# A change to a kernel

A Trainium2 kernel in raw Bass. Each change is traced through the code before it is run; then its result is given, and at the end why.

## The inputs

From the reference program:

~~~python
kernel_name = 'mk_vit_tower_d1_tok_img1024_r4_4554fd'
~~~

The reference program's inputs, by name, type and shape:

~~~text
x: float32 [16, 5, 128, 128]
L0_tok_W: float32 [320, 256]
L0_tok_gamma: float32 [256]
L0_attn_Wq: float32 [256, 1024]
L0_attn_Wk: float32 [256, 1024]
L0_attn_Wv: float32 [256, 1024]
L0_attn_Wg: float32 [256, 1024]
L0_attn_Wa: float32 [256, 16]
L0_attn_ba: float32 [16]
L0_attn_Wo: float32 [1024, 256]
L0_attn_gn_w: float32 [1024]
L0_attn_gn_b: float32 [1024]
L0_ffn_w_router: float32 [256, 8]
L0_ffn_w1: float32 [8, 256, 1024]
L0_ffn_b1: float32 [8, 1024]
L0_ffn_w2: float32 [8, 1024, 256]
L0_ffn_b2: float32 [8, 256]
~~~

## The kernel

This version passes the check below. Parts that the changes do not touch are left out, as marked.

~~~python
from contextlib import ExitStack
import numpy as np
import concourse.bass as bass
from concourse import mybir
F32 = mybir.dt.float32
F32R = mybir.dt.float32r
I32 = mybir.dt.int32
U32 = mybir.dt.uint32
ALU = mybir.AluOpType
ACT = mybir.ActivationFunctionType
AX = mybir.AxisListType
P = 128
B = 16
S = 256
NS = S // P
C, PATCH, SIDE = 5, 8, 128
FEAT = C * PATCH * PATCH
KT = FEAT // P
KREM = FEAT - KT * P
E = 256
# ... lines 21 to 23 left out
NP = DI // P
# ... lines 25 to 30 left out
TP = 2 * NS
GC = NP // 2
RING = 4
EPS = 1e-5
# ... lines 35 to 44 left out
EW = E + 5
LW = S + P
SP2 = 2 * S
def vit_layer(nc, xT, w_tok, gamma, wq, wk, wv, wg, wa, ba, wo, gn_w, gn_b,
# ... lines 49 to 51 left out
    with ExitStack() as ctx:
        def sb(name, shape, dt=F32):
            return ctx.enter_context(nc.sbuf_tensor(name, shape, dt))
# ... lines 55 to 57 left out
        cum_d = nc.dram_tensor("cum_scratch", (NPR, 2, H, LW), F32).ap()
# ... lines 59 to 89 left out
        wt = sb("wt", [P, KT + 1, E])
# ... lines 91 to 96 left out
        mid_f = sb("mid_f", [P, max(4096, 2 * BS * (EW + E) + NGEL * BLK)])
# ... lines 98 to 100 left out
        yo = [mid_f[:, 2 * BS * EW + NGEL * BLK + i * BS * E:2 * BS * EW + NGEL * BLK + (i + 1) * BS * E].rearrange("p (s n) -> p s n", s=BS) for i in range(2)]
# ... lines 102 to 107 left out
        h1 = sb("h1", [P, NS, E])
        turned = sb("turned", [P, NS * E])
# ... lines 110 to 112 left out
        h2 = sb("h2", [P, TP, E])
        xn2 = sb("xn2", [P, TP, EW])
        cumT = sb("cumT", [TP * H, P])
        ccs = sb("ccs", [P, TP * H])
        ncum = [sb(f"ncum{i}", [P, TP, H]) for i in range(2)]
        zb = sb("zb", [P, TP * H])
        za = sb("za", [P, TP * H])
        zm = sb("zm", [P, TP * H])
        la = sb("la", [P, TP, H])
        st = sb("st", [P, NS, 3])
        rs = sb("rs", [P, NS])
        mhalf = sb("mhalf", [P, NP])
        st1 = sb("st1", [P, NS, 3])
        st1u = sb("st1u", [P, NS, 3])
        rs1 = sb("rs1", [P, 2, NS])
        eps0 = sb("eps0", [P, NS])
# ... lines 129 to 175 left out
        bank = [ctx.enter_context(nc.psum_tensor(f"bank{i}", [P, 512], F32)) for i in range(8)]
# ... lines 177 to 191 left out
        M = {n: sem(n) for n in names}
# ... lines 193 to 199 left out
        def have(eng, name, n):
            if n > 0:
                eng.wait_ge(M[name], n)
        def pair(n):
            return 0 <= n < NPR
# ... lines 205 to 208 left out
        def _(sp):
            sp.dma_start(wt[:, 0:KT, :], w_tok[0:KT * P, :].rearrange("(k p) n -> p k n", p=P)).then_inc(M["wt_in"], 16)
            sp.dma_start(wt[0:KREM, KT, :], w_tok[KT * P:FEAT, :]).then_inc(M["wt_in"], 16)
            def load_patches(n):
                have(sp, "tok_ps", n)
                image = xT[:, n * S:(n + 1) * S]
                sp.dma_start(xt[:, 0:KT, :], image[0:KT * P, :].rearrange("(k p) n -> p k n", p=P)).then_inc(M["xt_in"], 16)
                sp.dma_start(xt[0:KREM, KT, :], image[KT * P:FEAT, :]).then_inc(M["xt_in"], 16)
# ... lines 217 to 219 left out
            def store_cum(p):
                sp.wait_ge(M["ct_copied"], p + 1)
                for u in range(2):
                    for s, cols in ((0, 0), (1, P), (1, 2 * P)):
                        t = NS * u + s
                        sp.dma_start(cum_d[p, u, :, cols:cols + P], cumT[t * H:(t + 1) * H, :]).then_inc(M["cum_out"], 16)
            def load_decay(p, c, u):
# ... lines 227 to 229 left out
                rows = cum_d[p, u:u + 1, 2 * c:2 * c + 2, :].rearrange("a h n -> a (h n)")
                sp.dma_start(dec[n % RING].rearrange("p h n -> p (h n)"), rows.broadcast_to([P, 2 * LW])).then_inc(M[f"dec_in{n % RING}"], 16)
            def load_h(p):
                sp.wait_ge(M["h_out"], 32 * (p + 1))
                have(sp, "h2_out", 32 * p)
                have(sp, "b_xn", TP * p)
                sp.dma_start(h2[:, :, :].rearrange("p (a s) n -> p a (s n)", a=2),
                             h_d[2 * p:2 * p + 2, :, :].rearrange("a p n -> p a n")).then_inc(M["hb_in"], 16)
            def store_h2(p, u):
                sp.wait_ge(M["h2_done"], 2 * p + u + 1)
                sp.dma_start(out[2 * p + u, :, :].rearrange("(s p) n -> p s n", p=P), h2[:, NS * u:NS * u + NS, :]).then_inc(M["h2_out"], 16)
            load_patches(0)
            for dst, src in ((gammaB[:, :], gamma.rearrange("(a n) -> a n", a=1).broadcast_to([P, E])),
# ... lines 243 to 246 left out
            def load_weight(i):
                have(sp, "ws_lo", i - 2)
# ... lines 249 to 251 left out
            load_patches(1)
# ... lines 253 to 256 left out
            load_patches(2)
            store_h(1)
            load_weight(4)
            store_cum(0)
# ... lines 261 to 263 left out
            def ahead(p, c, u):
                if c + 2 < NP:
                    load_decay(p, c + 2, u)
                elif pair(p + 1):
# ... lines 268 to 284 stand in the diff
                    if c == 7:
                        load_h(p)
                    ahead(p, c, 1)
# ... lines 288 to 295 left out
            def load_b2(e, par):
                sp.dma_start(b2_sb[par][:, :], b2[bass.ds(e, 1), :].broadcast_to([P, E])).then_inc(M[f"b_in{par}"], 16)
# ... lines 298 to 349 left out
        def _(pool):
            pool.memset(mhalf[:, :], -0.5).then_inc(M["mh_done"], 1)
# ... lines 352 to 358 left out
            def decay_rows(p, c, u):
# ... lines 360 to 365 left out
            def embed_rsqrt(n):
                v = rs1[:, :, :].rearrange("p j s -> p (j s)")
                pool.wait_ge(M["s1_ve"], n + 1)
                pool.tensor_tensor(v, v, mhalf[:, 0:2 * NS], ALU.pow).then_inc(M["s1_rs"], 1)
            def group_rsqrt(g):
                v = gr[:, :, :].rearrange("p c u -> p (c u)")
                pool.wait_ge(M["gv_done"], g + 1)
                pool.tensor_tensor(v, v, mhalf[:, 0:2 * GC], ALU.pow).then_inc(M["gr_done"], 1)
            def row_rsqrt(n):
                pool.wait_ge(M["b_ve"], n + 1)
                pool.tensor_tensor(rs[:, :], rs[:, :], mhalf[:, 0:NS], ALU.pow).then_inc(M["b_rs"], 1)
            def scatter(p, u):
                pool.wait_ge(M["tail_done"], 2 * (p + 1))
                pool.wait_ge(M["wall_done"], p + 1)
                pool.wait_ge(M["slot_done"], p + 1)
                for j in range(NS * TOPK * u, NS * TOPK * (u + 1)):
# ... lines 382 to 404 stand in the diff
                pool.wait_ge(M["y_done"], YB * (i + 1))
                pool.wait_ge(M["wsel_done"], i + 1)
                plain(pool)
                for s in range(BS):
                    pool.tensor_scalar(yo[par][:, s, :], yo[par][:, s, :], wsel[par][:, s:s + 1], None, ALU.mult).then_inc(M["y_w"], 1)
# ... lines 410 to 413 left out
                for s in range(BS):
                    pool.indirect_dma_start(out=out_rows, out_offset=bass.IndirectOffsetOnAxis(ap=tok[par][:, s:s + 1], axis=0),
                                            in_=yo[par][:, s, :], in_offset=None, compute_op=ALU.add,
# ... lines 417 to 425 left out
        def _(act):
            def keep_xnT(n):
# ... lines 428 to 433 left out
            def softplus(p):
# ... lines 435 to 441 left out
            def xn_hi(p):
                act.wait_ge(M["s1_xnT"], 2 * (p + 1))
                have(act, "g_ps", NP * p)
                act.activation(xn_sp[0][:, :, :].rearrange("p k n -> p (k n)"), xs[:, :, :].rearrange("p k n -> p (k n)"), ACT.Copy).then_inc(M["xh_done"], 1)
            def scaled_h(n):
                act.wait_ge(M["s1_rs"], n + 1)
                act.wait_ge(M["s1_xn"], NS * (n + 1))
                for s in range(NS):
                    act.activation(h1[:, s, :], h1[:, s, :], ACT.Copy, scale=rs1[:, 0, s:s + 1]).then_inc(M["s1_h"], 1)
            def keep_cum(p):
                act.wait_ge(M["ct_ps"], p + 1)
                have(act, "cum_out", 96 * p)
                act.activation(cumT[:, :], bank[6][0:TP * H, 0:P], ACT.Copy).then_inc(M["ct_copied"], 1)
# ... lines 455 to 457 left out
            def tanh_q(p, c):
                act.wait_ge(M["q_ps"], NP * p + c + 1)
                have(act, "sk_done", NP * p + c)
                act.activation(tq[:, :], bank[0][:, :], ACT.Tanh, scale=0.5).then_inc(M["tq_done"], 1)
            def tanh_k(p, c):
                act.wait_ge(M["k_ps"], NP * p + c + 1)
                act.wait_ge(M["sq_done"], NP * p + c + 1)
                act.activation(tq[:, :], bank[1][:, :], ACT.Tanh, scale=0.5).then_inc(M["tk_done"], 1)
            def tanh_g(p, c):
                act.wait_ge(M["g_ps"], NP * p + c + 1)
                if p == 0 and c == GC:
                    act.wait_ge(M["ws_lo"], 5)
                have(act, "gate_done", 4 * (p - 1) + c // 2 + 1)
                act.activation(tg[:, c, :], bank[2][:, :], ACT.Tanh, scale=0.5).then_inc(M["tg_done"], 1)
            def keep_v(p, i, source):
                t, n = i % TP, i // TP
                act.wait_ge(M["v_ps"], 2 * TP * p + i + 1)
                have(act, "o_ps", 2 * NP * (p - 1) + (2 * GC if n == 0 else 2 * NP))
                act.activation(v_sb[:, t, n * 512:(n + 1) * 512], bank[source][:, :], ACT.Copy).then_inc(M["v_done"], 1)
            def decay(p, c, u):
# ... lines 478 to 484 left out
            def keep_o(p, c):
                act.wait_ge(M["o_ps"], 2 * NP * p + 2 * c + 2)
                have(act, "yl_done", 4 * (p - 1) + c // 2 + 1)
                act.activation(osb[:, c, :], bank[3][:, :], ACT.Copy).then_inc(M["o_done"], 1)
            def affined(p, g, j):
                act.wait_ge(M["gn_step"], 6 * (2 * p + g + 1))
                for i in range(2 * j, 2 * j + 2):
                    for u in range(2):
                        o = osb[:, GC * g + i, u * S:(u + 1) * S]
                        act.activation(o, o, ACT.Identity, scale=gsc[:, i, u:u + 1], bias=gbi[:, i, u:u + 1]).then_inc(M["yn_done"], 1)
            def y_hi(p, g, j):
                act.wait_ge(M["gate_done"], 4 * p + 2 * g + j + 1)
                have(act, "wo_ps", 2 * (2 * p + g))
                act.activation(y_sp[0][:, 2 * j:2 * j + 2, :], osb[:, GC * g + 2 * j:GC * g + 2 * j + 2, :], ACT.Copy).then_inc(M["yh_done"], 1)
            def keep_x2(n):
                act.wait_ge(M["x2_ps"], n + 1)
                have(act, "lg_ps", n)
                act.wait_ge(M["s1_tps"], min(2 * (n // 2 + 3), B))
                act.activation(xn2T[:, :, :].rearrange("p k n -> p (k n)"), bank[7][:, :], ACT.Copy).then_inc(M["x2_done"], 1)
            def top_exp(n):
                p, u = n // 2, n % 2
                act.wait_ge(M["ntop_done"], n + 1)
                have(act, "wall_done", p)
# ... lines 508 to 586 stand in the diff
                if c == 2:
                    weight_hi(1)
# ... lines 589 to 654 left out
        def _(pe):
            pe.wait_ge(M["wt_in"], 32)
            def tokens(n):
# ... lines 658 to 662 left out
                for s in range(NS):
                    for k in range(KT + 1):
                        rows = P if k < KT else KREM
# ... lines 666 to 675 left out
            def logits(p):
# ... lines 677 to 682 left out
            def cum(p):
                pe.wait_ge(M["sp_la"], p + 1)
                pe.matmul(bank[6][:, 0:TP * H], upper[:, :], la[:, :, :].rearrange("p t n -> p (t n)"), start=True, stop=False,
                          skip_group_check=True)
                pe.matmul(bank[6][:, 0:TP * H].rearrange("p (u s n) -> p u s n", u=2, s=NS)[:, :, 1, :], ones[:, :],
                          la[:, 0:TP:NS, :], start=False, stop=True, skip_group_check=True).then_inc(M["cum_ps"], 1)
# ... lines 689 to 692 left out
            def values(p, i, target, free, count):
# ... lines 694 to 707 left out
            def queries(p, c):
                if p == 0 and c == 0:
# ... lines 710 to 716 stand in the diff
                    pe.wait_ge(M["ws_lo"], 3)
                have(pe, "sk_done", NP * p + c)
                have(pe, "v_done", 2 * TP * p + {1: 4}.get(c, 0))
                project(1, 1, c, "k_ps")
            def gates(p, c):
# ... lines 722 to 728 stand in the diff
                pe.wait_ge(M["sq_done"], NP * p + c + 1)
                pe.wait_ge(M["sk_done"], NP * p + c + 1)
# ... lines 731 to 738 left out
            def weighted(p, c, u):
# ... lines 740 to 742 left out
                pe.wait_ge(M["v_done"], 2 * TP * p + (0 if c < GC else TP) + NS * (u + 1))
# ... lines 744 to 751 left out
                                   start=False, stop=True)
                mm.then_inc(M["o_ps"], 1)
# ... lines 754 to 765 stand in the diff
                if p == 0 and g == 0 and u == 0:
                    pe.wait_ge(M["ws_lo"], 5)
                have(pe, free, count)
                pe.wait_ge(M["yl_done"], 4 * p + 2 * g + 2)
                for j in range(GC):
                    for s in range(NS):
                        for q, (wp, yp) in enumerate(three(wo_sp, y_sp)):
                            mm = pe.matmul(bank[7][:, s * E:(s + 1) * E], yp[:, j, u * S + s * P:u * S + (s + 1) * P], wp[:, GC * g + j, :],
# ... lines 774 to 776 left out
            def turn2(n, free, count):
                u = n % 2
                have(pe, free, count)
                pe.wait_ge(M["b_xn"], NS * (n + 1))
                for k in range(EC):
                    for s in range(NS):
                        mm = pe.transpose(bank[7][:, k * S + s * P:k * S + (s + 1) * P], xn2[:, NS * u + s, k * P:(k + 1) * P], ident[:, :])
                mm.then_inc(M["x2_ps"], 1)
            def route(n):
# ... lines 786 to 791 left out
            def ranks(p, free, count):
# ... lines 793 to 795 left out
                pe.matmul(bank[7][:, 0:TP * X], strict[:, :], seen, start=True, stop=False, skip_group_check=True)
                for t in range(1, TP + 1):
# ... lines 798 to 887 stand in the diff
            for c in range(NP):
                step(-1, c)
# ... lines 890 to 913 left out
            def layer2(i, par, chunks):
# ... lines 915 to 917 left out
                for c in chunks:
                    pe.wait_ge(M["gl_done"], HC * i + c + 1)
                    for s in range(BS):
                        for j, (wp, gp) in enumerate(three(w2_sp[par], g_sp)):
                            mm = pe.matmul(bank[6 + s // 2][:, (s % 2) * E:(s % 2 + 1) * E], gp[:, c, s * P:(s + 1) * P], wp[:, c, :],
# ... lines 923 to 942 left out
        def _(dve):
            def embed(n):
                dve.wait_ge(M["tok_ps"], n + 1)
                have(dve, "h_out", 16 * n)
                rows = bank[6][:, :].rearrange("p (s n) -> p s n", s=NS)
                dve.bn_stats(st1[:, :, :].rearrange("p s k -> p (s k)"), rows.rearrange("p s n -> p n s")).then_inc(M["s1_st"], 1)
                dve.wait_ge(M["s1_st"], n + 1)
                for s in range(NS):
                    dve.scalar_tensor_tensor(out=h1[:, s, :], in0=rows[:, s, :], scalar=st1[:, s, 1:2], in1=gammaB[:, :],
                                             op0=ALU.subtract, op1=ALU.mult).then_inc(M["s1_u"], 1)
# ... lines 953 to 969 left out
            def decay_logits(p):
# ... lines 971 to 976 left out
            def log_decay(p):
# ... lines 978 to 982 left out
            def running_sums(p):
# ... lines 984 to 989 left out
            def xn_lo(p):
                dve.wait_ge(M["xh_done"], p + 1)
                dve.tensor_tensor(xn_sp[1][:, :, :].rearrange("p k n -> p (k n)"), xs[:, :, :].rearrange("p k n -> p (k n)"),
                                  f32(xn_sp[0][:, :, :].rearrange("p k n -> p (k n)")), ALU.subtract).then_inc(M["xl_done"], 1)
# ... lines 994 to 997 left out
            def silu_q(p, c):
# ... lines 999 to 1001 left out
                dve.scalar_tensor_tensor(out=q_s[c % 2][:, :], in0=tq[:, :], scalar=1.0, in1=bank[0][:, :],
                                         op0=ALU.add, op1=ALU.mult).then_inc(M["sq_done"], 1)
            def silu_k(p, c):
# ... lines 1005 to 1007 left out
                dve.scalar_tensor_tensor(out=k_s[c % 2][:, :], in0=tq[:, :], scalar=1.0, in1=bank[1][:, :],
                                         op0=ALU.add, op1=ALU.mult).then_inc(M["sk_done"], 1)
            def decayed(p, c, u):
# ... lines 1011 to 1013 left out
                for hh in range(2):
                    dve.wait_ge(M["s_ps"], 2 * n + hh + 1)
                    dve.tensor_tensor(att[hh][:, :], bank[4 + hh][:, 0:LW], dec[n % RING][:, hh, :], ALU.mult).then_inc(M["mult_done"], 1)
            def head_stats(p, c):
                dve.wait_ge(M["o_done"], NP * p + c + 1)
                dve.bn_stats(gst[:, c, :, :].rearrange("p u k -> p (u k)"), osb[:, c, :].rearrange("p (u n) -> p n u", u=2)).then_inc(M["gst_done"], 1)
            def spread(p, g):
# ... lines 1021 to 1026 left out
                dve.tensor_tensor(gd[:, :, :], gst[:, cs, :, 1], gm[:, :, :], ALU.subtract).then_inc(M["gn_step"], 1)
                dve.wait_ge(M["gn_step"], 6 * n + 2)
                have(dve, "gn2_ps", n)
                dve.tensor_tensor(gt[:, :, :], gd[:, :, :], gd[:, :, :], ALU.mult).then_inc(M["gn_step"], 1)
                dve.wait_ge(M["gn_step"], 6 * n + 3)
                dve.scalar_tensor_tensor(out=gt[:, :, :], in0=gst[:, cs, :, 2], scalar=1.0 / S, in1=gt[:, :, :],
                                         op0=ALU.mult, op1=ALU.add).then_inc(M["gt2_done"], 1)
            def affine(n):
                dve.wait_ge(M["gn2_ps"], n + 1)
                dve.tensor_scalar(gr[:, :, :].rearrange("p c u -> p (c u)"), bank[7][:, 0:2 * GC], 16 * EPS, None, ALU.add).then_inc(M["gv_done"], 1)
            def affine_steps(p, g):
# ... lines 1038 to 1041 left out
                dve.tensor_tensor(gsc[:, :, :], gr[:, :, :], w, ALU.mult).then_inc(M["gn_step"], 1)
                dve.wait_ge(M["gn_step"], 6 * n + 4)
                dve.tensor_tensor(gd[:, :, :], gm[:, :, :], gsc[:, :, :], ALU.mult).then_inc(M["gn_step"], 1)
                dve.wait_ge(M["gn_step"], 6 * n + 5)
                dve.tensor_tensor(gbi[:, :, :], b, gd[:, :, :], ALU.subtract).then_inc(M["gn_step"], 1)
            def gated(p, g, j):
                cs = slice(GC * g + 2 * j, GC * g + 2 * j + 2)
                dve.wait_ge(M["yn_done"], 4 * GC * p + 2 * GC * g + 4 * (j + 1))
                dve.wait_ge(M["tg_done"], NP * p + GC * g + 2 * j + 2)
                dve.scalar_tensor_tensor(out=osb[:, cs, :], in0=tg[:, cs, :], scalar=1.0, in1=osb[:, cs, :],
                                         op0=ALU.add, op1=ALU.mult).then_inc(M["gate_done"], 1)
            def y_lo(p, g, j):
                cs = slice(GC * g + 2 * j, GC * g + 2 * j + 2)
                dve.wait_ge(M["yh_done"], 4 * p + 2 * g + j + 1)
                dve.tensor_tensor(y_sp[1][:, 2 * j:2 * j + 2, :], osb[:, cs, :], f32(y_sp[0][:, 2 * j:2 * j + 2, :]), ALU.subtract).then_inc(M["yl_done"], 1)
            def first_half(p, u):
                dve.wait_ge(M["wo_ps"], 4 * p + u + 1)
                dve.wait_ge(M["hb_in"], 16 * (p + 1))
                h = h2[:, NS * u:NS * u + NS, :].rearrange("p s n -> p (s n)")
                dve.tensor_tensor(h, bank[7][:, :], h, ALU.add).then_inc(M["h2a_done"], 1)
            def residual(n):
                p, u = n // 2, n % 2
                dve.wait_ge(M["wo_ps"], 4 * p + 3 + u)
                dve.wait_ge(M["h2a_done"], n + 1)
                rows = h2[:, NS * u:NS * u + NS, :]
                h = rows.rearrange("p s n -> p (s n)")
                dve.tensor_tensor(h, bank[7][:, :], h, ALU.add).then_inc(M["h2_done"], 1)
                dve.wait_ge(M["h2_done"], n + 1)
                dve.bn_stats(st[:, :, :].rearrange("p s k -> p (s k)"), rows.rearrange("p s n -> p n s")).then_inc(M["b_st"], 1)
                dve.wait_ge(M["b_st"], n + 1)
                dve.tensor_scalar(rs[:, :], st[:, :, 2], 1.0 / E, EPS, ALU.mult, ALU.add).then_inc(M["b_ve"], 1)
            def normed(n):
                p, u = n // 2, n % 2
                dve.wait_ge(M["b_rs"], n + 1)
                have(dve, f"scat{u}", 16 * NS * TOPK * p)
                for s in range(NS):
                    dve.tensor_scalar(xn2[:, NS * u + s, 0:E], h2[:, NS * u + s, :], st[:, s, 1:2], rs[:, s:s + 1], ALU.subtract, ALU.mult).then_inc(M["b_xn"], 1)
            def keep_logits(n):
                u = n % 2
                dve.wait_ge(M["lg_ps"], n + 1)
                dve.tensor_copy(lg[:, NS * u:NS * u + NS, :].rearrange("p s n -> p (s n)"), bank[7][:, 0:NS * X]).then_inc(M["lg_done"], 1)
            def choose(n):
                p, u = n // 2, n % 2
                ts = range(NS * u, NS * u + NS)
                mine = slice(NS * u, NS * u + NS)
                dve.wait_ge(M["lg_done"], n + 1)
# ... lines 1088 to 1091 left out
                dve.tensor_scalar(ntop[:, mine, 0], top[:, mine, 0], -1.0, None, ALU.mult).then_inc(M["ntop_done"], 1)
# ... lines 1093 to 1096 left out
                if u == 1:
                    dve.tensor_copy(xn2[:, :, EX:EX + TOPK], topi[:, :, 0:TOPK]).then_inc(M["tail_done"], 1)
                    dve.tensor_copy(xn2[:, :, NUM], number[:, TP * p:TP * p + TP]).then_inc(M["tail_done"], 1)
# ... lines 1100 to 1103 left out
                if u == 1:
                    dve.wait_ge(M["pick_done"], TP * TOPK * (p + 1))
                    have(dve, "rk_ps", p)
                    dve.tensor_tensor(both[:, :, :], pick[:, :, 0, :], pick[:, :, 1, :], ALU.add).then_inc(M["both_done"], 1)
            def weigh(p):
                dve.wait_ge(M["tope_done"], TP * (p + 1))
                dve.reciprocal(trec[:, :, 0], tsum[:, :, 0]).then_inc(M["trec_done"], 1)
                dve.wait_ge(M["trec_done"], p + 1)
                dve.tensor_tensor(xn2[:, :, WT:WT + TOPK], tope[:, :, 0:TOPK], trec[:, :, :].broadcast_to([P, TP, TOPK]), ALU.mult).then_inc(M["wall_done"], 1)
            def keep_ranks(p):
                dve.wait_ge(M["rk_ps"], p + 1)
                have(dve, "taken_done", p)
                dve.tensor_tensor(rank[:, :, :], bank[7][:, 0:TP * X].rearrange("p (t n) -> p t n", t=TP),
                                  taken[:, :].rearrange("p (a n) -> p a n", a=1).broadcast_to([P, TP, X]), ALU.add).then_inc(M["rank_done"], 1)
                dve.wait_ge(M["rank_done"], p + 1)
                dve.tensor_tensor(taken[:, :], bank[7][:, TP * X:(TP + 1) * X], taken[:, :], ALU.add).then_inc(M["taken_done"], 1)
            def place(p):
                for t in range(TP):
                    for k in range(TOPK):
                        j = TOPK * t + k
                        have(dve, "rsel_done", TP * TOPK * p + j)
                        dve.tensor_tensor_reduce(junk[:, :], rank[:, t, :], pick[:, t, k, :], 1.0, 0.0, ALU.mult, ALU.add,
                                                 rsel[:, j:j + 1]).then_inc(M["rsel_done"], 1)
                dve.wait_ge(M["rsel_done"], TP * TOPK * (p + 1))
                have(dve, "scat0", 16 * NS * TOPK * p)
# ... lines 1129 to 1219 stand in the diff
                if c in (1, 3, 4, 6, 7):
                    weight_lo({1: 0, 3: 1, 4: 2, 6: 3, 7: 4}[c])
                step(-1, c)
            dve.wait_ge(M["g_in"], 16 * 7)
            dve.tensor_scalar(gnwh[:, :], gnw[:, :], 0.5, None, ALU.mult).then_inc(M["gnh"], 1)
            dve.tensor_scalar(gnbh[:, :], gnb[:, :], 0.5, None, ALU.mult).then_inc(M["gnh"], 1)
# ... lines 1226 to 1229 left out
            def w_lo(name, parts, staged, par, i, q):
# ... lines 1231 to 1233 left out
                dve.tensor_tensor(lo, staged[par][:, cols], f32(hi), ALU.subtract).then_inc(M[f"{name}_lo"], 1)
# ... lines 1235 to 1247 left out
            dve.wait_ge(M["taken_done"], NPR)
            dve.wait_ge(M["tb_in"], 48)
            tb(dve.scalar_tensor_tensor(out=padf, in0=iota8[:, :], scalar=float(CAP), in1=cnt, op0=ALU.mult, op1=ALU.add))
# ... lines 1251 to 1271 left out
            def x_lo(i, par):
                for k in range(EC):
                    dve.wait_ge(M["xe_hi"], EC * i + k + 1)
                    dve.tensor_tensor(xe_sp[par][1][:, k, :], bank[k][:, 0:BLK], f32(xe_sp[par][0][:, k, :]), ALU.subtract).then_inc(M["xe_lo"], 1)
            def row_tails(i, par, n):
# ... lines 1277 to 1282 left out
                for k in range(TOPK):
                    dve.scalar_tensor_tensor(out=wpart[TOPK * par + k][:, :], in0=rows_f[par][:, :, EX + k], scalar=ecol[par][:, :],
                                             in1=rows_f[par][:, :, WT + k], op0=ALU.is_equal, op1=ALU.mult).then_inc(M["wk_done"], 1)
# ... lines 1286 to 1362 left out
~~~

## The check

Each version is built for the chip and then run in the instruction-level simulator with its race detector on. The run must end, and the outputs must be finite and agree with the reference within bounds. A version can fail by a data race, a semaphore race, a deadlock, NaN or inf, wrong values, a read of memory that it has not written, or a refusal by the build. The simulator fills memory that was never written with NaN and refuses most reads of bytes that still belong to an earlier tile.

## Change 1, to the kernel above

~~~diff
--- before.py
+++ after.py
@@ -268,17 +268,17 @@
                     load_decay(p + 1, c + 2 - NP, u)
             for p in range(NPR):
                 for c in range(NP):
-                    if c == 6 and pair(p + 1):
-                        store_cum(p + 1)
-                    ahead(p, c, 0)
                     if pair(p + 1):
-                        if c == 0:
-                            load_patches(2 * p + 3)
                         if c == 2:
                             store_h(2 * p + 2)
                         if c == 4:
                             store_h(2 * p + 3)
-                    if c == 2 and pair(p + 2):
+                        if c == 6:
+                            store_cum(p + 1)
+                    ahead(p, c, 0)
+                    if c == 0 and pair(p + 1):
+                        load_patches(2 * p + 3)
+                    if c == 3 and pair(p + 2):
                         load_patches(2 * p + 4)
                     if c in (5, 6) and pair(p - 1):
                         store_h2(p - 1, c - 5)
@@ -382,23 +382,21 @@
                     pool.indirect_dma_start(out=lists_d[:, :], out_offset=bass.IndirectOffsetOnAxis(ap=slot[:, j:j + 1], axis=0),
                                             in_=xn2[:, j // TOPK, :], in_offset=None).then_inc(M[f"scat{u}"], 16)
             for p in SPAN:
+                main, nxt, post, routed = pair(p), pair(p + 1), pair(p - 1), pair(p - 2)
                 for c in range(NP):
-                    nc_p, nc_c = (p, c + 1) if c + 1 < NP else (p + 1, 0)
-                    if pair(nc_p):
-                        decay_rows(nc_p, nc_c, 0)
-                    if c == 0 and pair(p + 1):
-                        embed_rsqrt(2 * p + 2)
-                    if c == 2 and pair(p + 1):
-                        embed_rsqrt(2 * p + 3)
-                    if c in (3, 4) and pair(p - 2):
-                        scatter(p - 2, c - 3)
-                    if c in (4, 5) and pair(p - 1):
+                    q, d = (p, c + 1) if c + 1 < NP else (p + 1, 0)
+                    if pair(q):
+                        decay_rows(q, d, 0)
+                        decay_rows(q, d, 1)
+                    if c == 0 and post:
+                        group_rsqrt(2 * p - 1)
+                    if c in (0, 2) and nxt:
+                        embed_rsqrt(2 * p + 2 + c // 2)
+                    if c in (2, 3) and routed:
+                        scatter(p - 2, c - 2)
+                    if c in (4, 5) and post:
                         row_rsqrt(2 * p - 2 + c - 4)
-                    if pair(nc_p):
-                        decay_rows(nc_p, nc_c, 1)
-                    if c == 0 and pair(p - 1):
-                        group_rsqrt(2 * p - 1)
-                    if c == 5 and pair(p):
+                    if c == 5 and main:
                         group_rsqrt(2 * p)
             pool.wait_ge(M["h2_out"], 16 * B)
             def add_rows(i, par):
@@ -508,79 +506,72 @@
                 for t in range(NS * u, NS * u + NS):
                     act.activation(tope[:, t, :], top[:, t, :], ACT.Exp, bias=ntop[:, t, :],
                                    accum_out=tsum[:, t, :]).then_inc(M["tope_done"], 1)
+            def last_step(p):
+                main, nxt = pair(p), pair(p + 1)
+                if nxt:
+                    keep_cum(p + 1)
+                    xn_hi(p + 1)
+                if main:
+                    y_hi(p, 0, 0)
+                    keep_o(p, 6)
+                    y_hi(p, 0, 1)
+                if nxt:
+                    tanh_q(p + 1, 0)
+                    keep_v(p + 1, 0, 2)
+                    decay(p + 1, 0, 0)
+                if main:
+                    keep_o(p, 7)
+                if nxt:
+                    tanh_k(p + 1, 0)
+                    keep_v(p + 1, 1, 0)
+                    decay(p + 1, 0, 1)
+                    tanh_g(p + 1, 0)
             def step(p, c):
                 main, nxt, post, routed = pair(p), pair(p + 1), pair(p - 1), pair(p - 2)
-                if c == 7 and nxt:
-                    xn_hi(p + 1)
+                if c == 7:
+                    last_step(p)
+                    return
                 if main and c > 0:
                     keep_o(p, c - 1)
-                if main and c + 1 < NP:
+                if c == 4 and nxt:
+                    keep_xnT(2 * p + 3)
+                if c == 6 and post:
+                    keep_x2(2 * p - 2)
+                if main:
                     tanh_q(p, c + 1)
                     decay(p, c + 1, 0)
-                if main:
-                    if c == 0:
-                        keep_v(p, 2, 2)
-                        keep_v(p, 3, 1)
-                    if c == 1:
-                        keep_v(p, 4, 2)
-                if nxt and c == 1:
-                    keep_xnT(2 * p + 2)
-                if post and c == 1:
-                    affined(p - 1, 1, 0)
-                if post and c == 2:
-                    affined(p - 1, 1, 1)
-                if main and c == 2:
-                    keep_v(p, 6, 2)
-                if main and c == 3:
-                    keep_v(p, 7, 2)
-                if post and c == 3:
+                    for i, source in {0: ((2, 2), (3, 1)), 1: ((4, 2),), 3: ((7, 2),)}.get(c, ()):
+                        keep_v(p, i, source)
+                if c in (1, 2) and post:
+                    affined(p - 1, 1, c - 1)
+                if c == 3 and post:
                     y_hi(p - 1, 1, 1)
-                if main and c == 6:
+                if c == 5 and nxt:
+                    softplus(p + 1)
+                if c == 6 and main:
                     affined(p, 0, 0)
-                if nxt and c == 6:
-                    keep_cum(p + 1)
-                if main and c + 1 < NP:
+                if main:
                     tanh_k(p, c + 1)
-                if post and c == 6:
-                    keep_x2(2 * p - 2)
-                if main and c == 1:
-                    keep_v(p, 5, 0)
-                if main and c + 1 < NP:
+                if c == 6 and post:
+                    keep_x2(2 * p - 1)
+                if main:
                     decay(p, c + 1, 1)
-                if main and c == 6:
-                    affined(p, 0, 1)
-                if nxt and c == 4:
-                    softplus(p + 1)
-                if main and c + 1 < NP:
-                    tanh_g(p, c + 1)
-                if nxt and c == 1:
-                    scaled_h(2 * p + 2)
-                if nxt and c == 3:
-                    scaled_h(2 * p + 3)
-                    keep_xnT(2 * p + 3)
-                if routed and c == 1:
+                    if c in (1, 2):
+                        keep_v(p, c + 4, 0)
+                if c == 0 and routed:
                     top_exp(2 * p - 4)
                     top_exp(2 * p - 3)
-                if post and c == 2:
+                if c == 1 and nxt:
+                    keep_xnT(2 * p + 2)
+                    scaled_h(2 * p + 2)
+                if c == 2 and post:
                     y_hi(p - 1, 1, 0)
-                if post and c == 6:
-                    keep_x2(2 * p - 1)
-                if c == 7:
-                    if nxt:
-                        decay(p + 1, 0, 0)
-                        tanh_q(p + 1, 0)
-                        keep_v(p + 1, 0, 2)
-                    if main:
-                        y_hi(p, 0, 0)
-                        keep_o(p, 7)
-                    if nxt:
-                        tanh_k(p + 1, 0)
-                        keep_v(p + 1, 1, 0)
-                    if main:
-                        y_hi(p, 0, 1)
-                    if nxt:
-                        decay(p + 1, 0, 1)
-                        tanh_g(p + 1, 0)
+                if c == 3 and nxt:
+                    scaled_h(2 * p + 3)
+                if c == 6 and main:
+                    affined(p, 0, 1)
+                if main:
+                    tanh_g(p, c + 1)
             def start(c):
                 if c == 0:
                     weight_hi(0)
@@ -710,7 +701,7 @@
                     pe.wait_ge(M["ws_lo"], 2)
                 pe.wait_ge(M["xl_done"], p + 1)
                 have(pe, "sq_done", NP * p + c)
-                have(pe, "v_done", 2 * TP * p + {1: 2, 3: 6}.get(c, 0))
+                have(pe, "v_done", 2 * TP * p + {1: 2, 3: 6, 4: 7}.get(c, 0))
                 project(0, 0, c, "q_ps")
             def keys(p, c):
                 if p == 0 and c == 0:
@@ -722,7 +713,7 @@
                 if p == 0 and c == 0:
                     pe.wait_ge(M["ws_lo"], 4)
                 have(pe, "tg_done", NP * p + c)
-                have(pe, "v_done", 2 * TP * p + {0: 1, 1: 3, 2: 5, 3: 7, 4: 8}.get(c, 0))
+                have(pe, "v_done", 2 * TP * p + {0: 1, 1: 3, 2: 5, 4: 8}.get(c, 0))
                 project(2, 3, c, "g_ps")
             def scores(p, c, u):
                 n = 4 * (NP * p + c) + 2 * u
@@ -754,12 +745,11 @@
             def gn_mean(p, g):
                 n = 2 * p + g
                 have(pe, "h2a_done", 2 * p + 2 if g == 1 else 0)
-                have(pe, "h2_done", 2 * p - 1 if g == 0 else 0)
+                have(pe, "h2_done", 2 * p if g == 0 else 0)
                 pe.wait_ge(M["gst_done"], GC * (n + 1))
                 pe.matmul(bank[7][:, 0:2 * GC], half[:, :], gst[:, GC * g:GC * g + GC, :, 1], start=True, stop=True).then_inc(M["gn1_ps"], 1)
             def gn_var(p, g):
                 n = 2 * p + g
-                have(pe, "h2_done", 2 * p if g == 0 else 0)
                 pe.wait_ge(M["gt2_done"], n + 1)
                 pe.matmul(bank[7][:, 0:2 * GC], half[:, :], gt[:, :, :].rearrange("p c u -> p (c u)"), start=True, stop=True).then_inc(M["gn2_ps"], 1)
             def out_proj(p, g, u, free, count):
@@ -798,90 +788,90 @@
                     mm = pe.matmul(bank[7][:, t * X:(TP + 1) * X], ones[:, :], seen[:, 0:(TP + 1 - t) * X], start=False, stop=(t == TP),
                                    skip_group_check=True)
                 mm.then_inc(M["rk_ps"], 1)
+            def last_step(p):
+                main, nxt = pair(p), pair(p + 1)
+                if main:
+                    scores(p, 7, 0)
+                if pair(p + 2):
+                    tokens(2 * p + 4)
+                if main:
+                    weighted(p, 7, 0)
+                    scores(p, 7, 1)
+                if nxt:
+                    if p + 1 == 0:
+                        pe.wait_ge(M["ws_lo"], 1)
+                    queries(p + 1, 0)
+                    values(p + 1, 0, 2, "tg_done", NP * (p + 1))
+                if main:
+                    weighted(p, 7, 1)
+                if nxt:
+                    keys(p + 1, 0)
+                    values(p + 1, 1, 0, "sq_done", NP * (p + 1) + 1)
+                    gates(p + 1, 0)
+                if main:
+                    out_proj(p, 0, 0, "lg_done", 2 * p)
+                    out_proj(p, 0, 1, "h2a_done", 2 * p + 1)
             def step(p, c):
                 main, nxt, post, routed = pair(p), pair(p + 1), pair(p - 1), pair(p - 2)
+                if c == 7:
+                    last_step(p)
+                    return
                 if main:
                     scores(p, c, 0)
-                    if c + 1 < NP:
-                        queries(p, c + 1)
-                if main:
+                    queries(p, c + 1)
                     if c == 0:
                         values(p, 2, 2, "tg_done", NP * p + 1)
                         values(p, 3, 1, "sk_done", NP * p + 1)
                     if c == 1:
                         values(p, 4, 2, "tg_done", NP * p + 2)
-                    if c == 2:
-                        values(p, 6, 2, "tg_done", NP * p + 3)
                     if c == 3:
                         values(p, 7, 2, "tg_done", NP * p + 4)
                 if c == 0 and post:
                     gn_mean(p - 1, 1)
+                if c == 1 and routed:
+                    ranks(p - 2, *(("gv_done", 2 * p) if post else ("taken_done", p - 2)))
+                if c == 2 and nxt:
+                    tokens(2 * p + 3)
+                if c == 4 and post:
+                    out_proj(p - 1, 1, 0, *(("taken_done", p - 1) if routed else ("gv_done", 2 * p)))
+                if c == 5 and main:
+                    gn_mean(p, 0)
+                if c == 6 and nxt:
+                    cum(p + 1)
+                if c == 6 and post:
+                    route(2 * p - 2)
+                if main:
+                    weighted(p, c, 0)
+                    scores(p, c, 1)
+                    keys(p, c + 1)
+                if c == 0 and post:
+                    gn_var(p - 1, 1)
                 if c == 1 and nxt:
                     turn(2 * p + 2)
+                if c == 1 and main:
+                    values(p, 5, 0, "sq_done", NP * p + 3)
+                if c == 2 and main:
+                    values(p, 6, 0, "sq_done", NP * p + 4)
+                if c == 4 and nxt:
+                    logits(p + 1)
+                if c == 5 and main:
+                    gn_var(p, 0)
+                if c == 6 and post:
+                    turn2(2 * p - 1, "lg_done", 2 * p - 1)
+                if main:
+                    gates(p, c + 1)
                 if c == 3 and nxt:
                     turn(2 * p + 3)
-                if c == 4 and nxt:
-                    logits(p + 1)
                 if c == 4 and post:
-                    out_proj(p - 1, 1, 0, *(("taken_done", p - 1) if routed else ("gv_done", 2 * p)))
+                    out_proj(p - 1, 1, 1, "h2_done", 2 * p - 1)
                 if c == 5 and post:
-                    out_proj(p - 1, 1, 1, *(("gt2_done", 2 * p + 1) if main else ("h2_done", 2 * p - 1)))
+                    turn2(2 * p - 2, *(("gv_done", 2 * p + 1) if main else ("h2_done", 2 * p)))
                 if c == 6 and nxt:
                     cum_rows(p + 1)
                 if c == 6 and post:
-                    turn2(2 * p - 2, *(("gv_done", 2 * p + 1) if main else ("h2_done", 2 * p)))
-                if c == 7:
-                    if pair(p + 2):
-                        tokens(2 * p + 4)
-                    if post:
-                        route(2 * p - 1)
-                if main:
-                    weighted(p, c, 0)
-                    scores(p, c, 1)
-                    if c + 1 < NP:
-                        keys(p, c + 1)
-                if c == 0 and post:
-                    gn_var(p - 1, 1)
-                if c == 1:
-                    if main:
-                        values(p, 5, 0, "sq_done", NP * p + 3)
-                    if nxt:
-                        tokens(2 * p + 3)
-                if c == 2 and routed:
-                    ranks(p - 2, *(("gv_done", 2 * p) if post else ("taken_done", p - 2)))
-                if c == 4 and main:
-                    gn_mean(p, 0)
-                if c == 5:
-                    if main:
-                        gn_var(p, 0)
-                    if nxt:
-                        cum(p + 1)
-                if c == 6 and post:
-                    route(2 * p - 2)
-                if main and c + 1 < NP:
-                    gates(p, c + 1)
-                if c == 6 and post:
-                    turn2(2 * p - 1, "lg_done", 2 * p - 1)
-                if c < 7:
-                    if main:
-                        weighted(p, c, 1)
-                    return
-                if nxt:
-                    if p + 1 == 0:
-                        pe.wait_ge(M["ws_lo"], 1)
-                    queries(p + 1, 0)
-                    values(p + 1, 0, 2, "tg_done", NP * (p + 1))
+                    route(2 * p - 1)
                 if main:
                     weighted(p, c, 1)
-                if nxt:
-                    keys(p + 1, 0)
-                    values(p + 1, 1, 0, "sq_done", NP * (p + 1) + 1)
-                if main:
-                    out_proj(p, 0, 0, "lg_done", 2 * p)
-                if nxt:
-                    gates(p + 1, 0)
-                if main:
-                    out_proj(p, 0, 1, "h2a_done", 2 * p + 1)
             tokens(0)
             pe.wait_ge(M["c_in"], 64)
             pe.wait_ge(M["c_sum"], 32)
@@ -1129,91 +1119,108 @@
                 have(dve, "scat1", 16 * NS * TOPK * p)
                 dve.scalar_tensor_tensor(out=slot[:, :], in0=idxf[:, :, :].rearrange("p t k -> p (t k)"), scalar=float(CAP), in1=rsel[:, :],
                                          op0=ALU.mult, op1=ALU.add).then_inc(M["slot_done"], 1)
+            def last_step(p):
+                main, nxt, post = pair(p), pair(p + 1), pair(p - 1)
+                if main:
+                    decayed(p, 7, 0)
+                if post:
+                    keep_logits(2 * p - 1)
+                if main:
+                    gated(p, 0, 1)
+                if nxt:
+                    xn_lo(p + 1)
+                if main:
+                    head_stats(p, 6)
+                    y_lo(p, 0, 0)
+                    decayed(p, 7, 1)
+                if nxt:
+                    silu_q(p + 1, 0)
+                if main:
+                    y_lo(p, 0, 1)
+                if nxt:
+                    silu_k(p + 1, 0)
+                if post:
+                    choose(2 * p - 2)
+                if main:
+                    first_half(p, 0)
+                    first_half(p, 1)
             def step(p, c):
                 main, nxt, post, routed = pair(p), pair(p + 1), pair(p - 1), pair(p - 2)
-                if main:
-                    decayed(p, c, 0)
-                if c == 7 and nxt:
-                    xn_lo(p + 1)
-                if c == 7 and post:
-                    keep_logits(2 * p - 1)
-                if c == 0 and post:
-                    head_stats(p - 1, NP - 1)
+                if c == 7:
+                    last_step(p)
+                    return
                 if c == 1 and post:
                     affine_steps(p - 1, 1)
+                if c == 6 and main:
+                    affine_steps(p, 0)
+                if main:
+                    decayed(p, c, 0)
+                if c == 5 and post:
+                    residual(2 * p - 1)
+                if c == 0 and post:
+                    head_stats(p - 1, 7)
+                if main:
+                    if c > 0:
+                        head_stats(p, c - 1)
+                    silu_q(p, c + 1)
+                if c == 0:
+                    if post:
+                        spread(p - 1, 1)
+                    if routed:
+                        choose(2 * p - 3)
                 if c == 1 and nxt:
                     embed_norm(2 * p + 2)
-                if c == 5 and nxt:
-                    log_decay(p + 1)
-                if main and c > 0:
-                    head_stats(p, c - 1)
-                if main and c == 6:
-                    affine_steps(p, 0)
-                if main and c + 1 < NP:
-                    silu_q(p, c + 1)
-                if routed and c == 1:
-                    choose(2 * p - 3)
-                if nxt and c == 2:
-                    embed(2 * p + 3)
-                if post and c == 2:
-                    gated(p - 1, 1, 0)
-                if post and c == 3:
+                if c == 2 and routed:
+                    place(p - 2)
+                if c == 3 and post:
                     y_lo(p - 1, 1, 0)
-                if nxt and c == 4:
-                    decay_logits(p + 1)
-                if post and c in (5, 6):
-                    normed(2 * p - 2 + c - 5)
-                if post and c == 6:
-                    keep_logits(2 * p - 2)
-                if main and c == 7:
-                    gated(p, 0, 0)
+                if c == 5:
+                    if post:
+                        normed(2 * p - 2)
+                    if main:
+                        spread(p, 0)
+                if c == 6:
+                    if post:
+                        normed(2 * p - 1)
+                        keep_logits(2 * p - 2)
+                    if nxt:
+                        running_sums(p + 1)
                 if main:
                     decayed(p, c, 1)
-                if post and c == 0:
-                    spread(p - 1, 1)
-                if post and c in (4, 5):
-                    residual(2 * p - 2 + c - 4)
-                if main and c + 1 < NP:
+                if c == 4 and post:
+                    residual(2 * p - 2)
+                if main:
                     silu_k(p, c + 1)
                 if c == 0:
+                    if post:
+                        affine(2 * p - 1)
                     if nxt:
                         embed(2 * p + 2)
+                if c == 1:
                     if post:
-                        affine(2 * p - 1)
+                        gated(p - 1, 1, 0)
+                    if routed:
+                        keep_ranks(p - 2)
+                        weigh(p - 2)
                 if c == 2:
-                    if routed:
-                        weigh(p - 2)
+                    if post:
+                        gated(p - 1, 1, 1)
+                    if nxt:
+                        embed(2 * p + 3)
+                if c == 3:
                     if nxt:
                         embed_norm(2 * p + 3)
                     if post:
-                        gated(p - 1, 1, 1)
-                    if routed:
-                        keep_ranks(p - 2)
-                        place(p - 2)
-                if c == 3 and post:
-                    y_lo(p - 1, 1, 1)
-                if c == 4 and main:
-                    spread(p, 0)
+                        y_lo(p - 1, 1, 1)
+                if c == 4 and nxt:
+                    decay_logits(p + 1)
                 if c == 5:
+                    if nxt:
+                        log_decay(p + 1)
                     if main:
                         affine(2 * p)
-                    if nxt:
-                        running_sums(p + 1)
-                if c == 7:
-                    if nxt:
-                        silu_q(p + 1, 0)
-                    if main:
-                        y_lo(p, 0, 0)
-                        gated(p, 0, 1)
-                    if nxt:
-                        silu_k(p + 1, 0)
-                    if main:
-                        y_lo(p, 0, 1)
-                    if post:
-                        choose(2 * p - 2)
-                    if main:
-                        first_half(p, 0)
-                        first_half(p, 1)
+                if c == 6 and main:
+                    gated(p, 0, 0)
             dve.memset(taken[:, :], 0.0).then_inc(M["gnh"], 1)
             dve.wait_ge(M["c_in"], 64)
             for c in range(NP):
~~~

### Trace

**Step 1. The diff, hunk by hunk.**
- SP queue: `store_cum(p + 1)` and `store_h` stay ahead of `ahead(p, c, 0)`. `load_patches(2 * p + 3)` goes after it, and `load_patches(2 * p + 4)` moves from c=2 to c=3.
- Pool: both `decay_rows` of the next c come first, then `group_rsqrt(2 * p - 1)`. `scatter` moves to c 2 and 3. `row_rsqrt(2 * p - 2 + c - 4)` stays at c 4 and 5.
- ACT: a new `last_step`; `keep_cum` moves into it; `softplus` moves to c=5; `keep_v(6)` reads bank 0 instead of bank 2.
- PE `queries`/`gates`: the `v_done` tables change (4: 7 added, 3: 7 removed).
- PE `gn_mean`: waits `h2_done` 2p; `gn_var` loses that wait.
- PE `step`: a new `last_step`; `tokens`, `turn`, `logits`, `ranks`, `cum`, `out_proj`, `turn2` and `route` move.
- DVE `step`: a new `last_step`; `residual(2p-1)` goes to the front part of c=5, `normed(2p-2)` comes later in c=5, `normed(2p-1)` is in c=6.

**Step 2. Values through banks 0 to 2.** Does the move of value 6 to bank 0 clash with a query or a gate? PE at c=2 issues `queries(p,3)`, `keys(p,3)`, then `values(p, 6, 0, "sq_done", NP * p + 4)`. The wait for 8p+4 means `silu_q(p,3)` has finished reading bank 0. The next writer of bank 0 is `queries(p,4)` at c=3, which waits `v_done` 8p+7, the copy of value 6. `queries(p,3)` waits 8p+6, the copy of value 5. Gate 3 no longer follows a value in bank 2, and gate 4 waits 8p+8, after value 7. ACT copies in the order 0,1 | 2,3 | 4,5 | 6 | 7, so the counts mean what they say. Those table entries close it.

**Step 3. Can the last step deadlock?** `queries(p+1,0)` needs `xl_done` p+2 from `xn_lo(p+1)`, which needs `xn_hi(p+1)`. ACT does that after `keep_cum(p+1)`, which needs `cum_rows(p+1)` on PE at c=6 and `cum_out` 96(p+1), the previous store. Before `xn_lo`, DVE passes `keep_logits(2p-1)` (PE `route(2p-1)`, c=6) and `gated(p,0,1)` (ACT `affined(p,0,1)`, c=6). `keep_o(p,7)` needs `weighted(p,7,1)`, whose `decayed(p,7,1)` precedes `silu_q(p+1,0)` on DVE. No cycle shows in the printed lines. SP blocks at c=6 on `store_cum(p+1)`, but the rows ACT needs before that, those of c=7, were loaded at SP c=5.

**Step 4. The c=6 chain.** PE issues `cum(p+1)`, `route(2p-2)`, `weighted`, `scores`, `keys(7)`, `turn2(2p-1)`, `gates(7)`, `cum_rows`, `route(2p-1)`. `turn2(2p-1)` waits `lg_done` 2p-1. DVE does `keep_logits(2p-2)` before `decayed(p,6,1)`, so that is met. `normed(2p-1)` needs Pool `row_rsqrt(2p-1)` at c=5. The chain moves forward. The bank-6 waits inside `tokens`, `logits` and `cum_rows` lie in left-out lines.

**Step 5. Bank 7.** `gn_mean(p,0)` at PE c=5 waits `h2_done` 2p, thus `residual(2p-1)`'s read of bank 7. PE issued `out_proj(p-1,1,1)` at the end of c=4, after waiting `h2_done` 2p-1, so `residual(2p-1)` can run. With `h2_done` 2p already met, `gn_var` does not miss its dropped wait. `turn2(2p-2)` waits `gv_done` 2p+1. This explains why `residual(2p-1)` was pulled forward, and raises the question of what else it writes.

**Step 6. Row statistics.** `st` is `[P, NS, 3]` and `rs` is `[P, NS]`: one copy each, not indexed by n. `residual(n)` ends with
`dve.bn_stats(st[:, :, :]...)` and
`dve.tensor_scalar(rs[:, :], st[:, :, 2], 1.0 / E, EPS, ...).then_inc(M["b_ve"], 1)`.
Pool then does `pool.wait_ge(M["b_ve"], n + 1)` and rewrites `rs` in place, incrementing `b_rs`. `normed(n)` waits `b_rs` n+1 and reads `st[:, s, 1:2]` and `rs[:, s:s + 1]`.

The old DVE order was `residual(2p-2)` in c=4, `normed(2p-2)` in c=5 before `decayed(p,5,1)`, then `residual(2p-1)`, then `normed(2p-1)` in c=6. Each pair was consumed before the next overwrite.

The new order for p=1 is: c=4 end, `residual(0)`; c=5 start, `decayed(1,5,0)`, `residual(1)`, `head_stats`, `silu_q`, then `normed(0)`; c=6, `normed(1)`. So `residual(1)` overwrites `st` and `rs` before `normed(0)` has read them.

**Step 7. Does anything order `residual(1)`'s write of `rs` after Pool's `row_rsqrt(0)`?** Its waits are `wo_ps` 4, `h2a_done` 2, `h2_done` 2 and `b_st` 2. None is `b_rs`. An indirect route has to be tried. Pool at c=4 issues `decay_rows(1,5,0)`, `decay_rows(1,5,1)`, then `row_rsqrt(0)`. The rows that DVE's `decayed(1,5,0)` can depend on come before `row_rsqrt(0)` on Pool. The next Pool product, `decay_rows(1,6,·)`, follows it but is wanted by DVE's `decayed(1,6,·)` only at c=6. `wo_ps` 4 comes from `out_proj(0,1,1)`, which depends on `h2_done` 1 and on `yl_done`, neither of them past `row_rsqrt(0)`. DVE's first wait on `b_rs` 1 is in `normed(0)`, after the overwrite.

DVE's write of `rs` and Pool's read and write of `rs` are therefore unordered on two engines. The Trainium skill's overview says the engines run in parallel and synchronise only through semaphores, with unsynchronised access to one memory a real hazard.

**Step 8. The values, even if the race fell kindly.** `normed(0)` would take the mean of image 1 from `st` and apply it to image 0's `h2` rows, and `rs` would hold image 1's variance, with or without the power applied. The same repeats for every later pair. These numbers stay finite but are wrong, so a value fault lies behind the race.

**Step 9. Remaining places.** `embed(2p+3)` waits `h_out` 16(2p+3); `store_h(2p+2)` at SP c=2 follows `scaled_h(2p+2)` at ACT c=1, so it is met. `y_hi(p-1,1,0)` at ACT c=2 and `y_hi(p-1,1,1)` at c=3 keep the `yh_done` order. `place(p-2)` at DVE c=2 feeds `scatter` at Pool c 2 and 3, with `weigh` at DVE c=1. Nothing earlier fails in the printed lines.

**Step 10. Weighing.** The fault is the single `st`/`rs` pair rewritten by `residual(2p-1)` before `normed(2p-2)`. Its first event, at p=1, c=5, is an unordered DVE write of `rs` against Pool's `row_rsqrt(0)`, which the race detector should report before outputs are compared. Wrong values rank second. A data race is forecast.

Verdict before the run: it fails with a data race (chance of passing: 4 in 100).

### Result

The version failed with a data race.

~~~text
RaceCondition: Single-core race (core 0)
WRITE(rs) without proper synchronization with prior op WRITE(rs) which is Pool instruction #80, but this WRITE is only synchronized with Pool instructions through #77.
Prior Instruction I-1113 :  PL TensorTensor wait:S[b_ve]>=1 out=[dt.float32@rs_set:[[2, 128], [1, 2]]] in=[dt.float32@rs_set:[[2, 128], [1, 2]], dt.float32@mhalf_set:[[8, 128], [1, 2]]] op=AluOpType.pow  update:S[b_rs]++1
Current Instruction I-11166 : DVE TensorScalarPtr wait:S[b_st]>=2 out=[dt.float32@rs_set:[[2, 128], [1, 2]]] in=[dt.float32@st_set+2:[[6, 128], [3, 2]], 0.00390625, 0.00001] op0=AluOpType.mult reverse0=False op1=AluOpType.add reverse1=False apply_transpose=False is_tensor_scalar_addr=False is_scalar_tensor_tensor=False is_tensor_tensor_scan=False negate_second_output=False  update:S[b_ve]++1
~~~

## Trying a fix

Steps 6 and 7 found this. I-1113 is Pool's `row_rsqrt(0)` (`b_ve` >= 1), Pool #80. I-11166 is `residual(1)`'s rewrite of `rs` (`b_st` >= 2), synchronized only through Pool #77. The repair must put `normed(0)`'s wait on `b_rs` first.

~~~diff
--- before.py
+++ after.py
@@ -1156,6 +1156,4 @@
                 if main:
                     decayed(p, c, 0)
-                if c == 5 and post:
-                    residual(2 * p - 1)
                 if c == 0 and post:
                     head_stats(p - 1, 7)
@@ -1178,4 +1176,5 @@
                     if post:
                         normed(2 * p - 2)
+                        residual(2 * p - 1)
                     if main:
                         spread(p, 0)
~~~

`normed(2 * p - 2)` now waits for Pool and consumes `st` and `rs` before `residual(2 * p - 1)` rewrites them. The residual still precedes `spread(p, 0)` and `decayed(p, 5, 1)`, so `gn_mean(p, 0)` can get `h2_done` 2p without a cycle: `silu_q(p, 6)` needs only queries that PE issued earlier. No count changes. The remaining risk is a second fault behind the first, in the many moved calls whose bodies are left out. Chance of passing: 82 in 100.

The patched version passed the check.

The pass confirms the order `normed(2 * p - 2)`, then `residual(2 * p - 1)`; it was not run on a chip. The patch cures the fault but gives up the residual's place ahead of `silu_q`. "The repair must put" is too strong: a separate `st` and `rs` per image would also do. "needs only queries" is false: `silu_q` reads `tq`, which ACT's `tanh_q` writes. The argument against a cycle also leaves out that the residual, and with it `h2_done` 2p, now stands behind `normed(2 * p - 2)` and its waits on `b_rs` and the scatter count, which Pool's queue must reach first. The waits in `decay_rows`, ahead of `row_rsqrt` on Pool, are in left-out lines, so the absence of a deadlock rests on the run.

## Why change 1 failed

Before the change, `normed(2 * p - 2)` waited `b_rs` before `residual(2 * p - 1)` was issued; that wait was the protection, and the patch puts it ahead of the residual again. The rule, from the skill's overview: engines are ordered only by semaphores. A chip is harmed too: whatever the timing, DVE's own order puts image 1's mean in `st` before `normed(0)` reads it (values not run).

The trace in hindsight. The forecast of a data race was right, and step 7 decided it. Step 1 is false in two places. "`store_h` stay ahead": in the earlier code both `store_h` calls followed `ahead(p, c, 0)`, and the change moves them before it. "`normed(2p-2)` comes later in c=5": in both versions it stands after `silu_q` and before `decayed(p, c, 1)`; what changed is that `residual(2p-1)` now precedes it. Neither bears on the finding.

Step 7's claim about `decay_rows` rested on left-out lines; the message settles that no such route ordered the write. Step 8 is too firm about `rs`: if Pool's `row_rsqrt(0)` reads before DVE's write and writes after it, `rs` holds image 0's result; the mean in `st` is image 1's in every case. Step 8's wrong values were not run, and the patched version removes that fault as well. Its pass shows no further failure in the orders of steps 2 to 5 and 9 under the simulator.

To carry over. When a reordering makes a producer run for the next item before the consumer of the last one, check each buffer it writes for a single copy, and whether the consumer that it now precedes held the only wait on another engine's in-place update.
